# A change to a kernel

A Trainium2 kernel in Tile for eight cores. Each change is traced through the code before it is run; then its result is given, and at the end why.

## The inputs

From the reference program:

~~~python
kernel_name = 'mk_xattn_ffn_d1_seqx_r2_ea7b79'
~~~

The reference program's inputs, by name, type and shape, before any split over the cores:

~~~text
x: bfloat16 [32, 100, 512]
ctx_1024: bfloat16 [32, 722, 512]
L0_xattn_ln_g: bfloat16 [512]
L0_xattn_ln_b: bfloat16 [512]
L0_xattn_w_in: bfloat16 [1024, 512]
L0_xattn_wp_w1: bfloat16 [128, 256]
L0_xattn_wp_b1: bfloat16 [128]
L0_xattn_wp_ln_g: bfloat16 [128]
L0_xattn_wp_ln_b: bfloat16 [128]
L0_xattn_wp_w2: bfloat16 [3, 128]
L0_xattn_wp_b2: bfloat16 [3]
L0_xattn_w_out: bfloat16 [512, 1024]
L0_xattn_b_out: bfloat16 [512]
L0_ffn_W: bfloat16 [8, 512, 512]
L0_ffn_b: bfloat16 [8, 512]
L0_ffn_logits: bfloat16 [8]
L0_ffn_u: bfloat16 [8]
~~~

## The kernel

This version passes the check below.

~~~python
from contextlib import ExitStack
import concourse.bass as bass
import concourse.tile as tile
from concourse import mybir
from concourse.masks import make_identity
BF = mybir.dt.bfloat16
F32 = mybir.dt.float32
U32 = mybir.dt.uint32
AF = mybir.ActivationFunctionType
ALU = mybir.AluOpType
AX = mybir.AxisListType
NB, NQ, NM, D, H, HD = 4, 100, 722, 512, 8, 128
NT = 6
NQ_ALL, NM_ALL = 32 * NQ, 32 * NM
GROUPS = [list(range(8))]
EPS = 1e-5
def input_shard_spec():
    dim0 = (("core_a", "core_b", "hbm"), None, None)
    return {"x": dim0, "ctx_1024": dim0}
def kernel(tc, ins, outs):
    nc = tc.nc
    V, A, G, PE, SP = nc.vector, nc.scalar, nc.gpsimd, nc.tensor, nc.sync
    out = outs[0]
    rows = [min(128, NM - t * 128) for t in range(NT)]
    A.preload_act_table_set("natural_log_exp_and_others")
    with ExitStack() as st:
        cp = st.enter_context(tc.sbuf_pool(name="const", bufs=1))
        sm = st.enter_context(tc.sbuf_pool(name="small", bufs=4))
        kk = st.enter_context(tc.sbuf_pool(name="kk", bufs=2))
        c3 = st.enter_context(tc.sbuf_pool(name="ctxp", bufs=3))
        early = ExitStack()
        ep = early.enter_context(tc.sbuf_pool(name="early", bufs=1))
        wk = early.enter_context(tc.sbuf_pool(name="earlyw", bufs=2))
        kp = st.enter_context(tc.psum_pool(name="kp", bufs=3))
        tp = st.enter_context(tc.psum_pool(name="tp", bufs=2))
        mp = st.enter_context(tc.psum_pool(name="mp", bufs=3))
        st.enter_context(tc.manual_schedule(engines={mybir.EngineType.PE, mybir.EngineType.Pool, mybir.EngineType.DVE, mybir.EngineType.Activation}))
        xt = cp.tile([NQ + 1, NB, D], BF, name="xt")
        gb8 = cp.tile([8, 128], BF, name="gb8")
        ctx = [c3.tile([128, NT, D], BF, name=f"ctx{b}", tag="ctx") for b in range(NB)]
        win = ep.tile([128, H, D], BF, name="win")
        cin = ins["ctx_1024"]
        def load_ctx(b, lo, hi):
            t1 = min(hi, 5)
            SP.dma_start(
                out=ctx[b][:, lo:t1, :],
                in_=cin[b, lo * 128:t1 * 128, :].rearrange("(t p) d -> p t d", p=128),
            )
            if hi == 6:
                SP.dma_start(out=ctx[b][:rows[5], 5, :], in_=cin[b, 640:NM, :])
        wv = ins["L0_xattn_w_in"].rearrange("(h p) d -> p h d", p=128)
        A.dma_start(out=gb8[0:4, :], in_=ins["L0_xattn_ln_g"].rearrange("(k p) -> k p", p=128))
        A.dma_start(out=gb8[4:8, :], in_=ins["L0_xattn_ln_b"].rearrange("(k p) -> k p", p=128))
        load_ctx(0, 0, 3)
        SP.dma_start(out=win[:, 0:4, :], in_=wv[:, 0:4, :])
        SP.dma_start(out=win[:, 4:8, :], in_=wv[:, 4:8, :])
        load_ctx(0, 3, 6)
        SP.dma_start(out=xt[:NQ], in_=ins["x"].rearrange("b n d -> n b d"))
        uu = cp.tile([1, 8], BF, name="uu")
        lg = cp.tile([1, 8], BF, name="lg")
        A.dma_start(out=uu[:], in_=ins["L0_ffn_u"][:].unsqueeze(0))
        A.dma_start(out=lg[:], in_=ins["L0_ffn_logits"][:].unsqueeze(0))
        load_ctx(1, 0, 6)
        load_ctx(2, 0, 6)
        for b in range(NB):
            SP.dma_start(out=xt[NQ:NQ + 1, b, :], in_=ins["L0_xattn_b_out"][:].unsqueeze(0))
        w1n = cp.tile([128, 2, HD], BF, name="w1n")
        SP.dma_start(out=w1n[:], in_=ins["L0_xattn_wp_w1"].rearrange("j (c d) -> j c d", c=2))
        vecs = {}
        for nm, key in (("b1", "L0_xattn_wp_b1"), ("lng", "L0_xattn_wp_ln_g"), ("lnb", "L0_xattn_wp_ln_b")):
            vecs[nm] = cp.tile([8, HD], BF, name=nm)
            SP.dma_start(out=vecs[nm][:], in_=ins[key][:].partition_broadcast(8))
        w2 = cp.tile([8, 3, HD], BF, name="w2")
        SP.dma_start(out=w2[:], in_=ins["L0_xattn_wp_w2"][:, :].partition_broadcast(8))
        b2 = cp.tile([8, 3], BF, name="b2")
        SP.dma_start(out=b2[:], in_=ins["L0_xattn_wp_b2"][:].partition_broadcast(8))
        load_ctx(3, 0, 6)
        ident = cp.tile([128, 128], BF, name="ident")
        make_identity(nc, ident[:])
        epsc = cp.tile([128, 1], F32, name="epsc")
        G.memset(epsc[:], EPS)
        pay = cp.tile([128, 12], F32, name="pay")
        G.memset(pay[:], 0.0)
        ones8 = cp.tile([8, 128], F32, name="ones8")
        G.memset(ones8[:], 1.0)
        idx1 = cp.tile([128, NQ], BF, name="idx1")
        G.affine_select(out=idx1[:], in_=ident[:, :NQ], compare_op=ALU.not_equal, fill=1.0, base=-NQ,
                        pattern=[[0, NQ]], channel_multiplier=1)
        row1 = cp.tile([128, NQ], BF, name="row1")
        G.memset(row1[:], 0.0)
        G.memset(row1[0:1, :], 1.0)
        fb = cp.tile([128, D], BF, name="fb")
        G.memset(fb[:], 0.0)
        Rd = cp.tile([128, NB, H, NQ], BF, name="Rd")
        G.memset(Rd[:], 0.0)
        sT = [cp.tile([128, 128], BF, name=f"sT{i}") for i in range(4)]
        for i in range(4):
            G.memset(sT[i][:], 0.0)
        identf = cp.tile([128, 128], F32, name="identf")
        V.tensor_copy(identf[:], ident[:])
        offd = cp.tile([128, 128], F32, name="offd")
        V.tensor_scalar(offd[:], ident[:], -1.0, 1.0, ALU.mult, ALU.add)
        gbc = cp.tile([128, 8], F32, name="gbc")
        WT = cp.tile([128, 4, H * HD], BF, name="WT")
        cT = [cp.tile([128, 4, NM], BF, name=f"cT{b}", tag="cT", bufs=3) for b in range(NB)]
        cacc = cp.tile([128, 4, NB, 2], F32, name="cacc")
        QT = cp.tile([128, H, NB, NQ], BF, name="QT")
        qr = cp.tile([8, NB, NQ], BF, name="qr")
        Mb = [cp.tile([128, H, HD + 2], BF, name=f"Mb{b}") for b in range(NB)]
        woT = cp.tile([128, H, D], BF, name="woT")
        w1T = cp.tile([128, 2, HD], BF, name="w1T")
        wf = cp.tile([128, 4, D], BF, name="wf")
        cf = cp.tile([128, 8], F32, name="cf")
        prv = cp.tile([12, 8, 128], F32, name="prv")
        xq = ep.tile([NQ, NB, D], BF, name="xq")
        xqT = ep.tile([128, 4, NB * NQ], BF, name="xqT")
        qc = ep.tile([NQ, NB, H, HD], BF, name="qc")
        cs = ep.tile([128, H, HD], BF, name="cs")
        crv = ep.tile([128, 8, HD], BF, name="crv")
        mvc = [cp.tile([128, NT, 2], F32, name=f"mvc{b}") for b in range(NB)]
        for b in range(NB):
            G.memset(mvc[b][:], 1.0)
        S = {}
        def one(shape, nm, dt=F32):
            return sm.tile(shape, dt, name=nm, bufs=1)
        def rs_act(r, v, P=128):
            A.activation(r, v, AF.Ln, bias=epsc[:P])
            A.activation(r, r, AF.Exp, scale=-0.5)
        def hs_dve(key, bn, P, n):
            n2, t1, t2 = (one([128, n], f"{nm}{key}")[:P] for nm in ("hn", "ht", "hr"))
            mean, m2 = bn[:, :, 1], bn[:, :, 2]
            V.tensor_tensor(n2, mean, mean, ALU.mult)
            V.scalar_tensor_tensor(n2, n2, float(HD), m2, ALU.mult, ALU.add)
            V.tensor_scalar(t1, m2, 1.0 / 127.0, 1.0, ALU.mult, ALU.add)
            V.reciprocal(t1, t1)
            V.tensor_scalar(t2, m2, 1.0 / 127.0, 1.0, ALU.mult, ALU.min)
            V.scalar_tensor_tensor(t2, t2, 2.0, t1, ALU.mult, ALU.mult)
            S["hs", key] = n2, t2
        def hs_act(key):
            n2, _ = S["hs", key]
            A.activation(n2, n2, AF.Ln)
            A.activation(n2, n2, AF.Exp, scale=-0.5)
        def gb_stage():
            gbp = tp.tile([128, 8], BF, name="gbp", tag="tr")
            PE.transpose(gbp[:], gb8[:], ident[0:8, 0:8])
            V.tensor_copy(gbc[:], gbp[:])
        def w_stage(hf, k0, ev):
            ps = tp.tile([128, 2, 512], BF, name="wtp", tag="tr")
            for k in (k0, k0 + 1):
                for h in range(4):
                    PE.transpose(ps[:, k - k0, h * HD:(h + 1) * HD], win[:, hf * 4 + h, k * 128:(k + 1) * 128], ident[:])
            ev(WT[:, k0:k0 + 2, hf * 512:(hf + 1) * 512], ps[:])
        def ln_s(b, t):
            if t == 0:
                S["mv", b] = mvc[b]
            p = rows[t]
            bn = sm.tile([128, 6], F32, name="bnc")
            V.bn_stats(bn[:p], ctx[b][:p, t, :])
            V.bn_aggr(S["mv", b][:p, t, :], bn[:p])
        def ln_r(b, g):
            r = one([128, 3], f"rc{b}{g}")
            rs_act(r[:], S["mv", b][:, 3 * g:3 * g + 3, 1])
            S["r", b, g] = r
        def ln_n(b, g, engines):
            r = S["r", b, g]
            nm = one([128, 3], f"nmc{b}{g}")
            V.scalar_tensor_tensor(nm[:], S["mv", b][:, 3 * g:3 * g + 3, 0], -1.0, r[:], ALU.mult, ALU.mult)
            for j in range(3):
                t = 3 * g + j
                p = rows[t]
                c = ctx[b][:p, t, :]
                if engines[j] is A:
                    A.activation(c, c, AF.Identity, bias=nm[:p, j:j + 1], scale=r[:p, j:j + 1])
                else:
                    engines[j].tensor_scalar(c, c, r[:p, j:j + 1], nm[:p, j:j + 1], ALU.mult, ALU.add)
        def c_T(b, g):
            ts = range(3 * g, 3 * g + 3)
            n = sum(rows[t] for t in ts)
            for k0 in (0, 2):
                ps = tp.tile([128, 2, 384], BF, name="ctp", tag="tr")
                for k in (k0, k0 + 1):
                    for t in ts:
                        p, j = rows[t], t - 3 * g
                        PE.transpose(ps[:, k - k0, j * 128:j * 128 + p], ctx[b][:p, t, k * 128:(k + 1) * 128], ident[:p, :p])
                for k in (k0, k0 + 1):
                    A.activation(cT[b][:, k, g * 384:g * 384 + n], ps[:, k - k0, :n], AF.Identity,
                                 bias=gbc[:, 4 + k:5 + k], scale=gbc[:, k:k + 1], accum_out=cacc[:, k, b, g:g + 1])
        def x_1():
            mv = one([NQ, NB, 2], "mvx")
            for b in range(NB):
                bn = sm.tile([NQ, 6], F32, name="bnx")
                V.bn_stats(bn[:], xt[:NQ, b, :])
                V.bn_aggr(mv[:, b, :], bn[:])
            S["mvx"] = mv
        def x_2():
            r1 = one([NQ, NB], "r1")
            rs_act(r1[:], S["mvx"][:, :, 1], NQ)
            vv = one([NQ, NB], "vv")
            V.tensor_tensor(vv[:], r1[:], r1[:], ALU.mult)
            V.tensor_tensor(vv[:], vv[:], S["mvx"][:, :, 1], ALU.mult)
            S["r1"], S["vv"] = r1, vv
        def x_3():
            r2 = one([NQ, NB], "r2")
            rs_act(r2[:], S["vv"][:], NQ)
            V.tensor_tensor(r2[:], r2[:], S["r1"][:], ALU.mult)
            nmx = one([NQ, NB], "nmx")
            V.scalar_tensor_tensor(nmx[:], S["mvx"][:, :, 0], -1.0, r2[:], ALU.mult, ALU.mult)
            for b in range(NB):
                V.tensor_scalar(xq[:, b, :], xt[:NQ, b, :], r2[:, b:b + 1], nmx[:, b:b + 1], ALU.mult, ALU.add)
        def x_T():
            for k in range(4):
                ps = tp.tile([128, NB * NQ], BF, name="xtp", tag="tr")
                for b in range(NB):
                    PE.transpose(ps[:, b * NQ:(b + 1) * NQ], xq[:, b, k * 128:(k + 1) * 128], ident[:NQ, :NQ])
                A.activation(xqT[:, k, :], ps[:], AF.Identity, bias=gbc[:, 4 + k:5 + k], scale=gbc[:, k:k + 1],
                             accum_out=pay[:, k:k + 1])
        def proj(lhs, p, dst, bn, now, between=None):
            for hf in range(2):
                if hf and between:
                    between()
                ps = kp.tile([128, 512], F32, name="kps", tag="kps")
                for k in range(4):
                    PE.matmul(ps[:p], lhs[:, k, :], WT[:, k, hf * 512:(hf + 1) * 512], start=k == 0, stop=k == 3)
                A.copy(dst[:, hf * 4:hf * 4 + 4, :], ps[:p].rearrange("p (h d) -> p h d", h=4))
                if now:
                    f_stats(dst, bn, hf * 4, hf * 4 + 4)
        def f_stats(dst, bn, lo=0, hi=H):
            for h in range(lo, hi, 2):
                V.bn_stats(bn[:, h:h + 2, :].rearrange("p h s -> p (h s)"), dst[:, h:h + 2, :].rearrange("p h d -> p d h"))
        def q_proj(b):
            qb = wk.tile([NQ, H, HD], BF, name="qb", bufs=4)
            bn = wk.tile([NQ, H, 3], F32, name="bnq", bufs=4)
            proj(xqT[:, :, b * NQ:(b + 1) * NQ], NQ, qb[:], bn[:], False)
            S["q", b] = qb, bn
        def q_stats(b):
            qb, bn = S["q", b]
            f_stats(qb, bn)
            hs_dve(f"q{b}", bn[:], NQ, H)
        def q_cen(b):
            qb, bn = S["q", b]
            G.tensor_tensor(qc[:, b], qb[:], bn[:, :, 1:2].to_broadcast([NQ, H, HD]), ALU.subtract)
        def q_hat(b):
            qb, _ = S["q", b]
            r, ratio = S["hs", f"q{b}"]
            qh = wk.tile([NQ, H, HD], BF, name="qh")
            V.tensor_tensor(qh[:], qb[:], r.unsqueeze(2).to_broadcast([NQ, H, HD]), ALU.mult)
            rb = wk.tile([NQ, H], BF, name="qrb")
            V.tensor_copy(rb[:], ratio)
            S["qh", b] = qh, rb
        def q_tr(b):
            qh, rb = S["qh", b]
            ps = tp.tile([128, 9 * NQ], BF, name="qtp", tag="tr")
            for h in range(H):
                PE.transpose(ps[:, h * NQ:(h + 1) * NQ], qh[:, h, :], ident[:NQ, :NQ])
            PE.transpose(ps[:8, H * NQ:], rb[:], ident[:NQ, :NQ])
            A.copy(QT[:, :, b, :], ps[:, :H * NQ].rearrange("p (h n) -> p h n", h=H))
            V.tensor_copy(qr[:, b, :], ps[:8, H * NQ:])
        def q_diag():
            for h in range(H):
                SP.dma_start(out=Rd[h:h + 1, :, h, :], in_=qr[h:h + 1])
        def corr(hf):
            ps = mp.tile([128, 4, HD], F32, name="csp", tag="mps")
            for j in range(4):
                h = hf * 4 + j
                for b in range(NB):
                    PE.matmul(ps[:, j, :], qc[:, b, h, :], qc[:, b, h, :], start=b == 0, stop=b == NB - 1)
            A.copy(cs[:, hf * 4:hf * 4 + 4, :], ps[:])
        def corr_swap():
            with tc.collective(replica_groups=GROUPS, shared_outs=[crv[:]], sems=1) as cc:
                inc = cc.remote_dma_broadcast_einops(crv[:], cs[:], remote_sem=cc.sems[0], rearrange="R p S f -> S p R f")
                cc.wait_inc(cc.sems[0], inc, acquire=[crv[:]])
        def corr_score():
            cr = one([128, HD], "cr")
            V.tensor_reduce(cr[:], crv[:].rearrange("p r f -> p f r"), AX.X, ALU.add)
            V.tensor_tensor(cr[:], cr[:], offd[:], ALU.mult)
            junk = one([128, HD], "crj")
            V.scalar_tensor_tensor(junk[:], cr[:], 1.0, cr[:], ALU.mult, ALU.mult, accum_out=pay[:, 8:9])
        def pay_sums():
            V.tensor_reduce(pay[:, 4:8], cacc[:].rearrange("p k b g -> p k (b g)"), AX.X, ALU.add)
        def share_sums():
            ps = mp.tile([12, 128], F32, name="ptp", tag="mps")
            PE.transpose(ps[:], pay[:], identf[:])
            payT = one([12, 128], "payT")
            V.tensor_copy(payT[:], ps[:])
            with tc.collective(replica_groups=GROUPS, shared_outs=[prv[:]], sems=1) as cc:
                inc = cc.remote_dma_broadcast_einops(prv[:], payT[:], remote_sem=cc.sems[0], repeat="R c p -> S c R p")
                cc.wait_inc(cc.sems[0], inc, acquire=[prv[:]])
        def k_tile(b, t, between=None):
            if t == 0:
                Kb = kk.tile([128, NT, H, HD], BF, name="Kb")
                Kh = kk.tile([128, NT, H, HD + 2], BF, name="Kh")
                bn = kk.tile([128, NT, H, 3], F32, name="bnk")
                V.memset(bn[:, NT - 1], 1.0)
                S["k", b] = Kb, Kh, bn
            Kb, Kh, bn = S["k", b]
            p = rows[t]
            proj(cT[b][:, :, t * 128:t * 128 + p], p, Kb[:p, t], bn[:p, t], 6 * b + t > 20, between)
        def k_stats(b, t):
            Kb, _, bn = S["k", b]
            f_stats(Kb[:rows[t], t], bn[:rows[t], t])
        def k_hs(b, lo, hi):
            bn = S["k", b][2]
            key = f"k{b}{lo}"
            hs_dve(key, bn[:, lo:hi].rearrange("p t h s -> p (t h) s"), 128, (hi - lo) * H)
            for u in range(lo, hi):
                S["kg", b, u] = key, u - lo
        def k_hat(b, t, E=None):
            E = E or G
            Kb, Kh, _ = S["k", b]
            key, j = S["kg", b, t]
            r, ratio = S["hs", key]
            p = rows[t]
            E.tensor_tensor(Kh[:p, t, :, 0:HD], Kb[:p, t], r[:p, j * H:(j + 1) * H].unsqueeze(2).to_broadcast([p, H, HD]), ALU.mult)
            E.tensor_copy(Kh[:p, t, :, HD:HD + 1], ratio[:p, j * H:(j + 1) * H].unsqueeze(2))
        def m_stage(b, i):
            Kb, Kh, _ = S["k", b]
            h0 = 3 * i
            n = min(3, H - h0)
            ps = mp.tile([128, 3, HD + 1], F32, name="mps", tag="mps")
            for j in range(n):
                for t in range(NT):
                    p = rows[t]
                    PE.matmul(ps[:, j, :], Kb[:p, t, h0 + j, :], Kh[:p, t, h0 + j, 0:HD + 1], start=t == 0, stop=t == NT - 1)
            A.copy(Mb[b][:, h0:h0 + n, 0:HD + 1], ps[:, :n, :])
        mlast = []
        def m_last(lo, hi):
            b = NB - 1
            Kb, Kh, _ = S["k", b]
            if lo == 0:
                for i in range(3):
                    mlast.append(mp.tile([128, 3, HD + 1], F32, name="mpl", tag="mps"))
            for h in range(H):
                for t in range(lo, hi):
                    p = rows[t]
                    PE.matmul(mlast[h // 3][:, h % 3, :], Kb[:p, t, h, :], Kh[:p, t, h, 0:HD + 1],
                              start=t == 0 and h % 3 == 0, stop=t == NT - 1 and h in (2, 5, 7))
            if hi == NT:
                for i in range(3):
                    n = min(3, H - 3 * i)
                    ev = V.tensor_copy if i == 1 else A.copy
                    ev(Mb[b][:, 3 * i:3 * i + n, 0:HD + 1], mlast[i][:, :n, :])
        def ffn_1():
            gm = one([1, 8], "gm")
            A.activation(gm[:], uu[:], AF.Ln)
            V.tensor_scalar(gm[:], gm[:], -1.0, 1e-18, ALU.mult, ALU.max)
            S["gm"] = gm
        def ffn_2():
            gm = S["gm"]
            A.activation(gm[:], gm[:], AF.Ln)
            V.scalar_tensor_tensor(gm[:], gm[:], -1.0, lg[:], ALU.mult, ALU.add)
            mx = one([1, 8], "mx")
            V.max(mx[:], gm[:])
            mi = one([1, 8], "mi", U32)
            V.max_index(mi[:], mx[:], gm[:])
            idx = SP.value_load(mi[0:1, 0:1], min_val=0, max_val=7)
            SP.dma_start(out=wf[:], in_=ins["L0_ffn_W"][bass.ds(idx, 1), :, :].rearrange("o (k p) e -> p (o k) e", p=128))
            SP.dma_start(out=fb[0:1, :], in_=ins["L0_ffn_b"][bass.ds(idx, 1), :])
        won = []
        def load_won(i):
            w = c3.tile([128, NT, D], BF, name=f"won{i}", tag="ctx")
            won.append(w[:, 0:4, :])
            SP.dma_start(out=w[:, 0:4, :], in_=ins["L0_xattn_w_out"].rearrange("(c p) e -> p c e", p=128)[:, :, i * D:(i + 1) * D])
        def wo_stage(h):
            ps = tp.tile([128, 2, D], BF, name="wop", tag="tr")
            for j in range(2):
                for c in range(4):
                    PE.transpose(ps[:, j, c * 128:(c + 1) * 128], won[h // 4][:, c, (h % 4 + j) * 128:(h % 4 + j + 1) * 128], ident[:])
            A.copy(woT[:, h:h + 2, :], ps[:])
        def w1_stage():
            ps = tp.tile([128, 2, HD], BF, name="w1p", tag="tr")
            for c in range(2):
                PE.transpose(ps[:, c, :], w1n[:, c, :], ident[:])
            V.tensor_copy(w1T[:], ps[:])
        def co_1():
            ps = mp.tile([128, 12], F32, name="gsp", tag="mps")
            for r in range(8):
                PE.matmul(ps[:], prv[:, r, :], identf[:12, :12], start=r == 0, stop=r == 7)
            gs = one([128, 8], "gs")
            V.tensor_scalar(gs[:, 0:4], ps[:, 0:4], 1.0 / NQ_ALL, None, ALU.mult)
            V.tensor_scalar(gs[:, 4:8], ps[:, 4:8], 1.0 / NM_ALL, None, ALU.mult)
            ghl = one([128, 2, 8], "ghl", BF)
            V.tensor_copy(ghl[:, 0, :], gs[:])
            V.tensor_tensor(ghl[:, 1, :], gs[:], ghl[:, 0, :], ALU.subtract)
            S["g"] = ghl
            red = one([12, 8], "red")
            V.tensor_reduce(red[:], prv[:], AX.X, ALU.add)
            S["red"] = red
        def co_2():
            gv = S["g"][:].rearrange("p i (s k) -> p k i s", s=2)
            ps = mp.tile([128, H, 2, 2], F32, name="gps", tag="mps")
            for h in range(H):
                for k in range(4):
                    PE.matmul(ps[:, h], WT[:, k, h * HD:(h + 1) * HD], gv[:, k], start=k == 0, stop=k == 3)
            fsb = one([128, H, 2, 2], "fsb")
            V.tensor_copy(fsb[:], ps[:])
            ft = one([128, 2, H], "ft")
            V.tensor_tensor(ft[:].rearrange("p s h -> p h s"), fsb[:, :, 0, :], fsb[:, :, 1, :], ALU.add)
            fhl = one([128, 2, 2, H], "fhl", BF)
            V.tensor_copy(fhl[:, 0], ft[:])
            V.tensor_tensor(fhl[:, 1], ft[:], fhl[:, 0], ALU.subtract)
            S["f"] = fhl
            ps = mp.tile([8, 1], F32, name="dps", tag="mps")
            PE.matmul(ps[:], S["red"][:], identf[:12, 8:9], start=True, stop=True)
            dc = one([8, 1], "dc")
            V.tensor_scalar(dc[:], ps[:], 2.0 ** -60, None, ALU.max)
            S["dc"] = dc
        def co_3():
            fhl, dc = S["f"], S["dc"]
            A.activation(dc[:], dc[:], AF.Ln)
            A.activation(dc[:], dc[:], AF.Exp, scale=0.5)
            A.activation(dc[:], dc[:], AF.Exp, scale=-5.0 / (NQ_ALL * HD * HD))
            ps = mp.tile([128, HD], F32, name="h1p", tag="mps")
            n = 0
            for i in range(2):
                for s in range(2):
                    PE.matmul(ps[:H, :], fhl[:, i, s, :], w1T[:, s, :], start=n == 0, stop=n == 3)
                    n += 1
            h1 = one([8, HD], "h1")
            V.tensor_tensor(h1[:], ps[:H, :], vecs["b1"][:], ALU.add)
            bn = one([8, 6], "bn8")
            mv = one([8, 2], "mv8")
            V.bn_stats(bn[:], h1[:])
            V.bn_aggr(mv[:], bn[:])
            S["h1"], S["mv8"] = h1, mv
        def co_4():
            h1, mv = S["h1"], S["mv8"]
            r8 = one([8, 1], "r8")
            rs_act(r8[:], mv[:, 1:2], 8)
            V.tensor_scalar(h1[:], h1[:], mv[:, 0:1], r8[:], ALU.subtract, ALU.mult)
            V.tensor_tensor(h1[:], h1[:], vecs["lng"][:], ALU.mult)
            V.tensor_tensor(h1[:], h1[:], vecs["lnb"][:], ALU.add)
            V.tensor_scalar(h1[:], h1[:], 0.0, None, ALU.max)
            lo = one([8, 3, HD], "lo")
            V.tensor_tensor(lo[:], w2[:], h1[:].unsqueeze(1).to_broadcast([8, 3, HD]), ALU.mult)
            l3 = one([8, 3], "l3")
            V.tensor_reduce(l3[:], lo[:], AX.X, ALU.add)
            V.tensor_tensor(l3[:], l3[:], b2[:], ALU.add)
            m3 = one([8, 1], "m3")
            V.tensor_reduce(m3[:], l3[:], AX.X, ALU.max)
            V.tensor_scalar(l3[:], l3[:], m3[:], None, ALU.subtract)
            S["l3"] = l3
        def co_5():
            l3 = S["l3"]
            s3 = one([8, 1], "s3")
            A.activation(l3[:], l3[:], AF.Exp, accum_out=s3[:])
            V.reciprocal(s3[:], s3[:])
            V.tensor_scalar(l3[:], l3[:], s3[:], None, ALU.mult)
            ca = one([8, 1], "ca")
            V.scalar_tensor_tensor(ca[:], l3[:, 1:2], S["dc"][:], l3[:, 0:1], ALU.mult, ALU.add)
            dg = one([8, 8], "dg")
            V.tensor_scalar(dg[:], identf[:8, :8], ca[:], None, ALU.mult)
            S["dg"], S["ww"] = dg, l3[:, 2:3]
        def co_6():
            ps = mp.tile([128, 8], F32, name="cfp", tag="mps")
            PE.matmul(ps[:], ones8[:], S["dg"][:], start=True, stop=True)
            V.tensor_copy(cf[:], ps[:])
            for h in range(H):
                if h % 2:
                    A.activation(QT[:, h], QT[:, h], AF.Copy, scale=cf[:, h:h + 1])
                else:
                    V.tensor_scalar(QT[:, h], QT[:, h], cf[:, h:h + 1], None, ALU.mult)
        def o_s(b):
            ps = tp.tile([8, 128], BF, name="stp", tag="tr")
            PE.transpose(ps[:], Mb[b][:, :, HD], ident[:])
            V.tensor_scalar(sT[b][:8], ps[:], S["ww"], None, ALU.mult)
        def o_mix(b):
            oT = lp.tile([128, H, NQ], BF, name="oT")
            for hf in range(2):
                ps = tp.tile([128, 4, NQ], F32, name="ops", tag="tr")
                for j in range(4):
                    h = hf * 4 + j
                    PE.matmul(ps[:, j, :], Mb[b][:, h, 0:HD], QT[:, h, b, :], start=True, stop=False)
                    PE.matmul(ps[:, j, :], sT[b][:], Rd[:, b, h, :], start=False, stop=True)
                ev = V.tensor_copy if hf else A.copy
                ev(oT[:, hf * 4:hf * 4 + 4, :], ps[:])
            S["oT", b] = oT
        def o_x(b):
            ps = kp.tile([128, D], F32, name="yps", tag="kps")
            PE.matmul(ps[:NQ], idx1[:NQ + 1], xt[:, b, :], start=True, stop=False)
            S["y", b] = ps
        def o_proj(b):
            oT, ps = S["oT", b], S["y", b]
            for h in range(H):
                PE.matmul(ps[:NQ], oT[:, h, :], woT[:, h, :], start=False, stop=h == H - 1)
            bn = sm.tile([NQ, 6], F32, name="bnf")
            mv = sm.tile([NQ, 2], F32, name="mvf")
            V.bn_stats(bn[:], ps[:NQ])
            V.bn_aggr(mv[:], bn[:])
            r = sm.tile([NQ, 1], F32, name="rf")
            rs_act(r[:], mv[:, 1:2], NQ)
            x1 = lp.tile([NQ, D], F32, name="x1")
            A.copy(x1[:], ps[:NQ])
            xh = lp.tile([NQ, D], BF, name="xh")
            V.tensor_scalar(xh[:], ps[:NQ], mv[:, 0:1], r[:], ALU.subtract, ALU.mult)
            S["xh", b], S["x1", b] = xh, x1
        def o_T(b):
            xh = S["xh", b]
            ps = tp.tile([128, 4, NQ], BF, name="ftp", tag="tr")
            for k in range(4):
                PE.transpose(ps[:, k, :], xh[:, k * 128:(k + 1) * 128], ident[:NQ, :NQ])
            fT = lp.tile([128, 4, NQ], BF, name="fT")
            A.copy(fT[:], ps[:])
            S["fT", b] = fT
        def o_ffn(b, cc):
            fT, x1 = S["fT", b], S["x1", b]
            ps = kp.tile([128, D], F32, name="fps", tag="kps")
            PE.matmul(ps[:NQ], row1[:], fb[:], start=True, stop=False)
            for k in range(4):
                PE.matmul(ps[:NQ], fT[:, k, :], wf[:, k, :], start=False, stop=k == 3)
            fin = lp.tile([NQ, D], BF, name="fin")
            V.tensor_tensor(fin[:], ps[:NQ], x1[:], ALU.add)
            inc = cc.remote_dma_broadcast_einops(every[b][:], fin[:], remote_sem=cc.sems[b], repeat="R p f -> S p R f")
            cc.wait_inc(cc.sems[b], inc, acquire=[every[b][:]])
            SP.dma_start(out=out.rearrange("(r b) p f -> b p r f", b=NB)[b], in_=every[b][:])
        def open_late():
            early.close()
            p = st.enter_context(tc.sbuf_pool(name="late", bufs=2, reuse_waits="tile"))
            return p, [p.tile([NQ, 8, D], BF, name=f"every{b}", tag="every", bufs=NB) for b in range(NB)]
        gb_stage()
        for t in range(3):
            ln_s(0, t)
        ln_r(0, 0)
        w_stage(0, 0, V.tensor_copy)
        ln_n(0, 0, (A, V, G))
        w_stage(0, 2, A.copy)
        c_T(0, 0)
        w_stage(1, 0, V.tensor_copy)
        w_stage(1, 2, V.tensor_copy)
        for t in range(3, 6):
            ln_s(0, t)
        ln_r(0, 1)
        ln_n(0, 1, (V, G, G))
        ln_at = {2: [6], 3: [7, 8], 4: [9, 10], 5: [11], 6: [12, 13], 7: [14, 15], 8: [16, 17], 9: [18, 19], 10: [20, 21],
                 11: [22, 23]}
        steps = {}
        def at(n, f, *a):
            steps.setdefault(n, []).append((f, a))
        def run(n):
            for f, a in steps.pop(n, ()):
                f(*a)
        at(-0.5, x_1)
        at(0, x_2)
        at(1, x_3)
        at(1, c_T, 0, 1)
        at(0, ffn_1)
        at(1, ffn_2)
        at(3, x_T)
        for b in range(NB):
            at(4 + b, q_proj, b)
            at(4.5 + b, q_stats, b)
            at(5 + b, q_cen, b)
            at(11, hs_act, f"q{b}")
            at(12 + b, q_hat, b)
            at(13 + b, q_tr, b)
        for n, ms in ln_at.items():
            for m in ms:
                b, t = m // 6, m % 6
                at(n - 0.8, ln_s, b, t)
                if m % 3 == 2:
                    at(n, ln_r, b, t // 3)
                    at(n + 0.5, ln_n, b, t // 3, (A, V, G))
                    at(n + 1.5, c_T, b, t // 3)
        for n in range(21):
            at(n + 0.5, k_stats, n // 6, n % 6)
        for b in range(NB):
            for lo, hi in ((0, 3), (3, 6)) if b < 3 else ((0, 3), (3, 5), (5, 6)):
                n = 6 * b + hi - 1 + (0.5 if b < 3 or lo == 0 else 0)
                at(n, k_hs, b, lo, hi)
                at(n + 0.5, hs_act, f"k{b}{lo}")
                if b < 3 or lo == 0:
                    for u in range(lo, hi):
                        at(n + 0.5 + (u - lo) * (1 if b < 3 else 0.5), k_hat, b, u)
        for b, n in ((0, 11), (1, 16)):
            at(n, m_stage, b, 0)
            at(n, m_stage, b, 1)
            at(n + (b > 0), m_stage, b, 2)
        at(8, load_won, 0)
        at(11, load_won, 1)
        at(9, corr, 0)
        at(9, corr, 1)
        at(9, corr_swap)
        at(11, w1_stage)
        at(12, corr_score)
        at(12.5, pay_sums)
        at(13, share_sums)
        at(14, wo_stage, 0)
        at(15, wo_stage, 2)
        at(17, q_diag)
        at(17, wo_stage, 4)
        at(18, wo_stage, 6)
        at(15, co_1)
        at(15.5, co_2)
        at(16.5, co_3)
        at(16.5, co_4)
        at(18, co_5)
        at(19, co_6)
        at(20, o_s, 0)
        at(20, o_s, 1)
        at(20, o_mix, 0)
        at(21, m_stage, 2, 0)
        at(21, m_stage, 2, 1)
        at(21, o_x, 0)
        at(21, o_proj, 0)
        at(22, m_stage, 2, 2)
        at(22, o_mix, 1)
        at(22, o_T, 0)
        at(22.5, o_s, 2)
        lp = every = None
        for n in range(24):
            run(n - 0.8)
            k_tile(n // 6, n % 6, lambda: run(n - 0.5))
            run(n)
            if n == 17:
                lp, every = open_late()
        rest = {}
        for n in sorted(steps):
            for f, a in steps[n]:
                rest.setdefault(f.__name__, []).append((f, a))
        print(rest)
        k_hat(3, 3)
        k_hat(3, 4, V)
        hs_act("k35")
        m_last(0, 3)
        k_hat(3, 5, V)
        o_x(1)
        o_proj(1)
        with tc.collective(replica_groups=GROUPS, shared_outs=[e[:] for e in every], sems=NB) as cc:
            o_ffn(0, cc)
            m_last(3, 5)
            o_mix(2)
            m_last(5, 6)
            o_T(1)
            o_x(2)
            o_proj(2)
            o_s(3)
            o_ffn(1, cc)
            o_mix(3)
            o_T(2)
            o_x(3)
            o_proj(3)
            o_ffn(2, cc)
            o_T(3)
            o_ffn(3, cc)
~~~

## The check

Each version is built for the chip and then run in the instruction-level simulator with its race detector on. The run must end, and the outputs must be finite and agree with the reference within bounds. A version can fail by a data race, a semaphore race, a deadlock, NaN or inf, wrong values, a read of memory that it has not written, or a refusal by the build. The simulator fills memory that was never written with NaN and refuses most reads of bytes that still belong to an earlier tile. Tile gives a tile its slot at its first write; tiles of one tag take their slots in the order in which the code first writes them, while other ready work may be reordered; a deadlock over slots is found when the kernel is built.

## Change 1, to the kernel above

~~~diff
--- before.py
+++ after.py
@@ -173,10 +173,10 @@
                     A.activation(c, c, AF.Identity, bias=nm[:p, j:j + 1], scale=r[:p, j:j + 1])
                 else:
                     engines[j].tensor_scalar(c, c, r[:p, j:j + 1], nm[:p, j:j + 1], ALU.mult, ALU.add)
-        def c_T(b, g):
+        def c_T(b, g, ks=(0, 2)):
             ts = range(3 * g, 3 * g + 3)
             n = sum(rows[t] for t in ts)
-            for k0 in (0, 2):
+            for k0 in ks:
                 ps = tp.tile([128, 2, 384], BF, name="ctp", tag="tr")
                 for k in (k0, k0 + 1):
                     for t in ts:
@@ -517,15 +517,15 @@
             p = st.enter_context(tc.sbuf_pool(name="late", bufs=2, reuse_waits="tile"))
             return p, [p.tile([NQ, 8, D], BF, name=f"every{b}", tag="every", bufs=NB) for b in range(NB)]
         gb_stage()
+        w_stage(0, 0, A.copy)
+        w_stage(0, 2, A.copy)
         for t in range(3):
             ln_s(0, t)
         ln_r(0, 0)
-        w_stage(0, 0, V.tensor_copy)
         ln_n(0, 0, (A, V, G))
-        w_stage(0, 2, A.copy)
-        c_T(0, 0)
         w_stage(1, 0, V.tensor_copy)
         w_stage(1, 2, V.tensor_copy)
+        c_T(0, 0)
         for t in range(3, 6):
             ln_s(0, t)
         ln_r(0, 1)
@@ -559,7 +559,8 @@
                 if m % 3 == 2:
                     at(n, ln_r, b, t // 3)
                     at(n + 0.5, ln_n, b, t // 3, (A, V, G))
-                    at(n + 1.5, c_T, b, t // 3)
+                    at(n + 1.5, c_T, b, t // 3, (0,))
+                    at(n + 2, c_T, b, t // 3, (2,))
         for n in range(21):
             at(n + 0.5, k_stats, n // 6, n % 6)
         for b in range(NB):
~~~

### Trace

1. Hunks in order.
 - `c_T(b, g, ks=(0, 2))`: the k0 loop takes its values from `ks`. It touches tag `tr` in pool `tp`, `cT[b]`, and `cacc[:, k, b, g:g + 1]`.
 - Prologue: `w_stage(0, 0)` and `w_stage(0, 2)` move ahead of the first layer norm, both evacuated by `A.copy`. `c_T(0, 0)` moves behind both `w_stage(1, ...)` calls. Touches `tr` banks, `WT`, `win`, `cT[0]`.
 - Steps: `c_T` for b ≥ 1 is split. k = 0, 1 go at n + 1.5 and k = 2, 3 at n + 2.

2. Prologue: can an engine block on something issued later? `w_stage` reads `win` and `ident`. `win` is filled by two SP loads issued after `load_ctx(0, 0, 3)`, and those loads wait on no compute. Activation then holds copy, copy, `ln_r`, `ln_n`. PE holds the `gb8` transpose, four `w_stage` calls, then `c_T(0, 0)`. With two `tr` slots, the third `w_stage` waits for the first `A.copy`, which needs only PE transposes already ahead of it. No cycle forms.

3. Operands of the moved evacuation: `A.copy` reads PSUM and writes BF to SBUF `WT[:, k0:k0 + 2, ...]`. The Trainium skill's PSUM page gives ScalarE PSUM reads at any dtype, so this is legal. `c_T(0, 0)` needs `gbc`, written in `gb_stage`, and its `cT[0]` columns 0 to 383 still precede `k_tile(0, 0)`.

4. Are both new keys executed? The loop calls `run(n - 0.8)`, `run(n - 0.5)` and `run(n)` for n = 0 to 23. First group, m = 8 at n = 3: keys 4.5 (inside trip 5) and 5. Middle, m = 14 at n = 7: keys 8.5 and 9. Last, m = 23 at n = 11: keys 12.5 (inside trip 13) and 13. All are run.

5. Does `k_tile` still find `cT` complete? `cT[1]` group 0 finishes at 5 and is read in trip 6. Group 1 finishes at 7 and is read from trip 9. `cT[2]` finishes at 9 and 10, read from trips 12 and 15. `cT[3]` finishes at 12 and 13, read from trips 18 and 21. Its slot came from `cT[0]`, last read in trip 5. The projections are served.

6. Does the later half hold a `ctx` slot too long? `won0` replaces `ctx[1]` at 8, and `ctx[1]` is last read at 7. `won1` replaces `ctx[2]` at 11, last read at 10. Each release comes from work earlier in program order.

7. The other output of `c_T` is `accum_out=cacc[:, k, b, g:g + 1]`. Who reads it, and when? `pay_sums` does: `V.tensor_reduce(pay[:, 4:8], cacc[:].rearrange(...), AX.X, ALU.add)`, registered by `at(12.5, pay_sums)`. It reads all 4 × 4 × 2 values per partition.

8. Order at 12.5 by hand. The `ln_at` loop registers `c_T(3, 1, (0,))` at 12.5 before `pay_sums` is appended, so `cacc[:, 0:2, 3, 1]` is written first. `c_T(3, 1, (2,))` is registered at 13. In trip 13, `run(12.5)` runs between the halves of `proj`, and `run(13)` only after `k_tile` returns. `pay_sums` is therefore written before the writes of `cacc[:, 2, 3, 1]` and `cacc[:, 3, 3, 1]`.

9. Could anything have filled those two columns earlier? `cacc` is allocated by `cp.tile([128, 4, NB, 2], F32, name="cacc")`, and no memset of it appears. The only writer is the `accum_out`, and each index (k, b, g) is written once. `pay` is memset, but `pay` is the destination here.

10. Could the scheduler put the write first? DVE and Activation are both under `manual_schedule`, and dependencies follow program order. The later Activation write counts as a write after a read and waits for the reduction. No race arises; the reduction always reads two unwritten floats per partition.

11. Consequence: the fill is NaN, so `pay[:, 6:8]` becomes NaN. `share_sums` at 13 transposes `pay` through `identf`, and `co_1` carries the values on into the coefficients. The originating event is the read of unwritten `cacc`.

12. Weighing: prologue, slots and `cT` timing hold. The certain fault, on every schedule, is `pay_sums` at 12.5 reading `cacc[:, 2:4, 3, 1]` before the half moved to 13 writes it. The forecast is a read of never-written memory, with NaN as its visible form if the check reports values first.

Verdict before the run: it reads memory that it has not written, or goes out of bounds (chance of passing: 3 in 100).

### Result

The version read memory that it had not written, or went out of bounds.

~~~text
concourse.bass_interp.WorkerFailure: Worker process crashed during simulation: 3 (exit code 1), 4 (exit code 1), 5 (exit code 1), 6 (exit code 1), 7 (exit code 1), 8 (exit code 1)
Worker 3 raised RuntimeError: Attempt to read data for sbuf tensor cacc_205 (id: 41) accessed memory that's partially uninitialized
(The other workers' errors are in this exception's `raised`, and on stderr.)
~~~

## Trying a fix

Step 8 of the trace found this fault: `cacc_205` is `cacc`, and its uninitialized part is `cacc[:, 2:4, 3, 1]`, read by `pay_sums` at 12.5. The reduction has to follow `c_T(3, 1, (2,))` at 13 and still precede `share_sums`.

~~~diff
--- before.py
+++ after.py
@@ -583,5 +583,5 @@
         at(11, w1_stage)
         at(12, corr_score)
-        at(12.5, pay_sums)
+        at(13, pay_sums)
         at(13, share_sums)
         at(14, wo_stage, 0)
~~~

At key 13 the list holds `c_T(3, 1, (2,))` from the `ln_at` loop, then `pay_sums`, then `share_sums`, so all 32 values of `cacc` per partition are written before the reduction and `pay` is complete before its transpose. No tile is added and no slot order changes. DVE waits for Activation copies that need only earlier PE transposes. A second fault hidden in the moved prologue remains possible but unlikely. Chance of passing: 93 in 100.

The patched version passed the check.

The pass confirms that moving `pay_sums` to 13 cures the fault; the patched version was not run on a chip. It adds the order that the data needs, and keeps both the split of `c_T` and the new prologue. It gives up the place of the reduction between the two halves of `proj` in trip 13. Leaving only `c_T(3, 1)` whole at 12.5 would be another place to mend.

## Why change 1 failed

A read gets the bytes that writes issued before it have left, since Tile takes dependencies in the code's own order: a write that the code issues later waits for the read instead of feeding it. The rule rests on that order of issue, together with the message and the pass. Before the change, the whole `c_T(3, 1)` stood at 12.5, registered ahead of `pay_sums`.

A chip (not run) would be harmed too: by the code, the reduction would add old bytes in place of two real sums, and the result feeds the shared means.

The trace in hindsight. Steps 8 and 9 decided the case, and both hold: the first puts the late half behind the reduction, the second shows that nothing else fills the two floats, since one `c_T` call covers each (k, b, g) and no memset touches `cacc`. The NaN of step 11 was never reached, because the simulator refused the read itself. The patched version keeps the prologue, the `tr` order and the `cT` timing of the change, and its pass agrees with steps 2 to 6.

To carry over. When a step is split and half of it is issued later, list every buffer the late half writes, accumulator outputs included, and check that each reader's key still comes after it, or later in registration order at the same key.
